# A change to a kernel

A Trainium2 kernel in raw Bass for eight cores. Each change is traced through the code before it is run; then its result is given, and at the end why.

## The inputs

From the reference program:

~~~python
kernel_name = 'mk_macaron_d2_jaxref_r8_9ea596'
~~~

The reference program's inputs, by name, type and shape, before any split over the cores:

~~~text
L0_attn_x: float32 [32, 256, 128]
L0_attn_w_qkv: float32 [384, 128]
L0_attn_w_proj: float32 [128, 128]
L0_attn_b_proj: float32 [128]
L0_ffn_W_r: float32 [128, 128]
L0_ffn_W_k: float32 [128, 128]
L0_ffn_W_v: float32 [128, 128]
L0_ffn_mu_r: float32 [128]
L0_ffn_mu_k: float32 [128]
L1_attn_W_qkv: float32 [128, 3072]
L1_attn_b_qkv: float32 [3072]
L1_attn_W_out: float32 [1024, 128]
L1_attn_b_out: float32 [128]
L1_ffn_weight: float32 [128, 128]
L1_ffn_alpha: float32 [1]
L1_ffn_bias: float32 [128]
~~~

## The kernel

This version passes the check below. Parts that the changes do not touch are left out, as marked.

~~~python
from contextlib import ExitStack
import numpy as np
import concourse.bass as bass
import concourse.mybir as mybir
from concourse.bass_utils import run_bass_kernel_spmd
F32 = mybir.dt.float32
F32R = mybir.dt.float32r
ALU = mybir.AluOpType
ACT = mybir.ActivationFunctionType
AX_X = mybir.AxisListType.X
CORES = 8
BATCH, S, C = 32, 256, 128
NB = BATCH // CORES
P = 128
J = S // P
H, D = 16, 64
HD = H * D
PAIRS = H // 2
# ... lines 19 to 21 left out
VW = 96
# ... lines 23 to 28 left out
HOP, CHAIN = 0.43, 0.36
AGAIN = 3.3
# ... lines 31 to 36 left out
def wait(eng, sem, value):
    if value > 0:
        eng.wait_ge(sem, value)
class Pair:
    def __init__(self, n):
        self.n = n
        self.b, self.pr = divmod(n, PAIRS)
        self.slot = n % 2
# ... lines 45 to 47 left out
    def exists(self):
        return 0 <= self.n < NB * PAIRS
def macaron_kernel(nc, x_in, w_qkv0, w_proj0, b_proj0, W_r, W_k, W_v, mu_r, mu_k,
                   W_qkv1, b_qkv1, W_out1, b_out1, w_tern, alpha, bias_tern, pos_t, x_out):
    ctx = ExitStack()
    with ctx:
        def sb(name, shape, dt=F32):
            return ctx.enter_context(nc.sbuf_tensor(name, shape, dt))
        def sem(name):
            return ctx.enter_context(nc.semaphore(name))
        def sems(prefix, names):
            return {n: sem(f"{prefix}_{n}") for n in names.split()}
        x = sb("x", [P, NB, J, C])
        ident, ones = sb("ident", [P, P]), sb("ones", [P, P])
# ... lines 62 to 66 left out
        FR, FK, FV, WQ, WK, WV, WP, TW = range(8)
# ... lines 68 to 79 left out
        WORK = 8 * S
        work = sb("work", [P, NB, WORK])
        def tile(at, count):
            return work[:, :, at * S:(at + count) * S]
# ... lines 84 to 89 left out
        wout = sb("wout", [P, PAIRS, C])
        bqkv = sb("bqkv", [P, 3, PAIRS])
        bqk = bqkv[:, 0:2]
        bv_row = sb("bv_row", [1, C])
        pos = sb("pos", [P, S])
        x_hi, x_lo = sb("x_hi", [P, NB, S], F32R), sb("x_lo", [P, NB, S], F32R)
        qk_parts = sb("qk_parts", [P, 2, 4, PAIRS, S], F32R)
        q_twice, k_ones = qk_parts[:, :, 0], qk_parts[:, :, 1]
        k_parts, q_rest = qk_parts[:, :, 2], qk_parts[:, :, 3]
        k_sum = sb("k_sum", [P, 2, S])
        v1 = sb("v1", [P, J, H, VW])
        nm1 = sb("nm1", [P, 2, 2 * J])
        m_rows = sb("m_rows", [2 * J, 2, P], F32R)
        p1 = sb("p1", [P, 2, 2, J, S])
        rden1 = sb("rden1", [P, 2, 2, J])
        outputs = sb("outputs", [P, 4 * HD])
        o1 = outputs[:, 0:J * HD].rearrange("p (j h d) -> p j h d", j=J, h=H)
        o1T = outputs[:, J * HD:J * HD + PAIRS * S].rearrange("p (i t) -> p i t", i=PAIRS)
        w1_raw = outputs[:, 0:3 * HD]
        banks = [ctx.enter_context(nc.psum_tensor(f"bank{i}", [P, 512], F32)) for i in range(8)]
        def halves(b, w=C):
            return banks[b][:, 0:J * w].rearrange("p (j c) -> p j c", j=J)
# ... lines 112 to 125 left out
        def setup_sync(sp):
# ... lines 127 to 140 left out
            for half in range(2):
                sp.dma_start(pos[half * D:(half + 1) * D, :], pos_t).then_inc(u["attn1_b_loaded"], 16)
# ... lines 143 to 146 left out
            for par, row in ((0, D), (1, 0)):
                sp.dma_start(k_ones[row:row + 1, par].bitcast(F32).rearrange("o i (h c) -> o (i h) c", c=P),
                             ones[0:PAIRS * J, :]).then_inc(u["ones_rows"], 16)
# ... lines 150 to 153 left out
        def setup_pool(pool):
            pool.memset(ident[:, :], 0.0).then_inc(u["ident_zeroed"], 1)
            pool.wait_ge(u["ident_zeroed"], 1)
            pool.affine_select(out=ident[:, :], in_=ident[:, :], compare_op=ALU.not_equal, fill=1.0, base=0,
# ... lines 158 to 162 left out
        def zeros_pool(par):
            def run(pool):
                pool.memset(k_ones[:, par].bitcast(F32), 0.0).then_inc(u["attn1_zeroed"], 1)
            return run
        def setup_pe(pe):
            for _ in range(WARM_UP):
                pe.transpose(banks[MU_BANK][:, 0:P], ident[:, :], ident[:, :])
            pe.wait_ge(u["ffn_w_loaded"], 16 * 5)
            pe.transpose(banks[MU_BANK][:, 0:2], mu_rows[:, :], ident[0:2, 0:2]).then_inc(u["mu_ready"], 1)
            pe.transpose(banks[FR_BANK][:, 0:P], w_raw[:, FR, :], ident[:, :]).then_inc(u["ffn_wT_ready"], 1)
            for i, k in enumerate((FK, FV)):
                mm = pe.transpose(banks[FKV_BANK][:, i * P:(i + 1) * P], w_raw[:, k, :], ident[:, :])
            mm.then_inc(u["ffn_wT_ready"], 1)
        def zeros_dve(dve):
            dve.memset(q_rest[:, 0].bitcast(F32), 0.0).then_inc(u["attn1_zeroed"], 1)
        def zeros_act(act):
            act.wait_ge(u["consts_ready"], N_CONSTS)
            act.activation(q_rest[:, 1].rearrange("p i (h c) -> p (i h) c", c=P),
                           ones[:, :].unsqueeze(1).to_broadcast([P, PAIRS * J, P]), ACT.Copy,
                           scale=0.0).then_inc(u["attn1_zeroed"], 1)
        def setup_dve(dve):
            dve.wait_ge(u["mu_ready"], 1)
            dve.tensor_copy(mu[:, 0:2], banks[MU_BANK][:, 0:2]).then_inc(u["mu_ready"], 1)
            dve.tensor_scalar(mu[:, 2:4], banks[MU_BANK][:, 0:2], -1.0, 1.0, ALU.mult, ALU.add).then_inc(u["mu_ready"], 1)
            dve.wait_ge(u["mu_ready"], 3)
            dve.wait_ge(u["ffn_wT_ready"], 1)
            for out, share in ((wT[:, FR, :], mu[:, 0:1]), (wr_prev[:, :], mu[:, 2:3])):
                dve.tensor_scalar(out, banks[FR_BANK][:, 0:P], share, None, ALU.mult).then_inc(u["ffn_w_ready"], 1)
        def setup_act(act):
            act.wait_ge(u["mu_ready"], 3)
            act.wait_ge(u["ffn_wT_ready"], 2)
            for out, share in ((wT[:, FK, :], mu[:, 1:2]), (wk_prev[:, :], mu[:, 3:4])):
                act.activation(out, banks[FKV_BANK][:, 0:P], ACT.Copy, scale=share).then_inc(u["ffn_w_ready"], 1)
            act.activation(wT[:, FV, :], banks[FKV_BANK][:, P:2 * P], ACT.Copy, scale=0.25).then_inc(u["ffn_w_ready"], 1)
        N_FFN_W = 5
        def late_setup_pe(pe):
            pe.wait_ge(u["attn0_w_loaded"], 16 * 2)
            pe.matmul(banks[ATTN0_BANK][:, 0:P], w_raw[:, WQ, :], w_raw[:, WK, :], start=True, stop=True)
            for i, k in enumerate((WV, WP)):
                mm = pe.transpose(banks[ATTN0_BANK][:, (i + 1) * P:(i + 2) * P], w_raw[:, k, :], ident[:, :])
            mm.then_inc(u["attn0_wT_ready"], 1)
            pe.wait_ge(u["mu_ready"], 3)
            pe.wait_ge(u["tern_w_loaded"], 16 * 2)
            pe.transpose(banks[TERN_BANK][:, 0:P], w_raw[:, TW, :], ident[:, :]).then_inc(u["tern_wT_ready"], 1)
            pe.wait_ge(u["tern_abs"], 1)
            pe.matmul(banks[TERN_BANK][:, P:P + 1], ones[:, :], tern[:, 0:1], start=True, stop=True
                      ).then_inc(u["tern_sum"], 1)
        def late_setup_act(act):
            at = banks[ATTN0_BANK]
            act.wait_ge(u["attn0_wT_ready"], 1)
            act.activation(w_A[:, :], at[:, 0:P], ACT.Copy, scale=ATTN0_SCALE).then_inc(u["attn0_w_ready"], 1)
            act.copy(wT[:, WV:WP + 1, :].rearrange("p k c -> p (k c)"), at[:, P:3 * P]).then_inc(u["attn0_w_ready"], 1)
        def tern_abs_dve(dve):
            dve.wait_ge(u["tern_w_loaded"], 16 * 2)
            dve.tensor_reduce(tern[:, 0:1], w_raw[:, TW, :], AX_X, ALU.add,
                              apply_absolute_value=True).then_inc(u["tern_abs"], 1)
        def late_setup_dve(dve):
            at = banks[TERN_BANK]
# ... lines 221 to 245 left out
        def w1_hi_act(i):
            def run(act):
                cols, (hi, _) = w1_piece(i)
                act.wait_ge(u["attn1_w_loaded"], 16)
                act.copy(hi, w1_raw[:, cols]).then_inc(u["w1_hi"], 1)
# ... lines 251 to 257 left out
        def v_ones_pool(pool):
            pool.memset(v1[:, :, :, D:VW], 1.0).then_inc(u["v_ones"], 1)
        def bqkv_pe(pe):
            pe.wait_ge(u["ffn_w_ready"], N_FFN_W)
            pe.wait_ge(u["attn1_b_loaded"], 16 * 4)
            pe.transpose(banks[BQKV_BANK][:, 0:3 * PAIRS], bqkv_rows[:, :],
                         ident[0:3 * PAIRS, 0:3 * PAIRS]).then_inc(u["bqkv_T_ready"], 1)
        def bqkv_act(act):
            act.wait_ge(u["bqkv_T_ready"], 1)
            act.copy(bqkv[:, :, :].rearrange("p z i -> p (z i)"),
                     banks[BQKV_BANK][:, 0:3 * PAIRS]).then_inc(u["bqk_ready"], 1)
        def bv_row_pe(pe):
            pe.wait_ge(u["bqk_ready"], 1)
            for i in range(PAIRS):
                mm = pe.matmul(banks[BQKV_BANK][0:1, P:2 * P], bqkv[:, 2, i:i + 1], wout[:, i, :],
                               start=(i == 0), stop=(i == PAIRS - 1))
            mm.then_inc(u["bv_row_ready"], 1)
        def bv_row_act(act):
            act.wait_ge(u["bv_row_ready"], 1)
            act.copy(bv_row[:, :], banks[BQKV_BANK][0:1, P:2 * P]).then_inc(u["bv_row_copied"], 1)
        def bout_pe(pe):
            pe.wait_ge(u["bv_row_copied"], 1)
            pe.matmul(banks[BQKV_BANK][:, P:2 * P], ones[0:1, :], bv_row[:, :], start=True, stop=True
                      ).then_inc(u["bv_rows_ready"], 1)
        def bout_dve(dve):
            dve.wait_ge(u["bias_loaded"], 16 * 3)
            dve.wait_ge(u["bv_rows_ready"], 1)
            dve.tensor_tensor(bout_b[:, :], bout_b[:, :], banks[BQKV_BANK][:, P:2 * P],
                              ALU.add).then_inc(u["bout_ready"], 1)
        LN = "stats moments var_ready rstd xn_ready t_ready"
        LN_PLAN = (("dve", "stats", 0.4), ("dve", "moments", 0.15), ("pool", "deviation", 0.96),
                   ("dve", "normalise", 0.51), ("pe", "turn", 0.22))
# ... lines 290 to 311 left out
        def turn_tokens(pe, q, s, out):
            for j in range(J):
                pe.wait_ge(q["xn_ready"], J * s + j + 1)
                mm = pe.transpose(out[:, j, :], xn[:, s, j, :], ident[:, :])
            mm.then_inc(q["t_ready"], 1)
        def bank_a(s):
            return banks[2 * s][:, 0:S]
        def bank_b(s):
            return banks[2 * s + 1][:, 0:S]
        def ffn_layer(q, before):
            first = before is None
            PLAN = LN_PLAN + (("act", "turned", 0.27), ("pe", "keys", 0.85), ("pe", "gates", 0.85, SIDE),
                              ("act", "relu", 0.27), ("act", "square", 0.31), ("act", "gate", 0.27, SIDE),
                              ("pe", "values", 0.43), ("dve", "branch", 0.34), ("dve", "update", 0.34))
            def pe(eng, step, s):
                if step == "turn":
# ... lines 328 to 330 left out
                elif step == "keys":
# ... lines 332 to 334 left out
                    eng.matmul(bank_a(s), wT[:, FK, :], xT[:, s, 1:1 + S], start=True, stop=False)
                    eng.matmul(bank_a(s), wk_prev[:, :], xT[:, s, 0:S], start=False, stop=True).then_inc(q["k_ready"], 1)
                elif step == "gates":
# ... lines 338 to 341 left out
                    for j in range(J):
                        eng.matmul(two(bank_b(s))[:, j, :], xT[:, s, 1 + j::J], wT[:, FR, :], start=True, stop=False)
                        mm = eng.matmul(two(bank_b(s))[:, j, :], xT[:, s, j:S:J], wr_prev[:, :], start=False, stop=True)
                    mm.then_inc(q["r_ready"], 1)
                elif step == "values":
                    eng.wait_ge(q["kact_ready"], s + 1)
                    for j in range(J):
                        mm = eng.matmul(two(bank_a(s))[:, j, :], kact[:, s, j::J], wT[:, FV, :], start=True, stop=True)
                    mm.then_inc(q["kv_ready"], 1)
            def act(eng, step, s):
                if step == "turned":
                    eng.wait_ge(q["t_ready"], s + 1)
                    eng.copy(in_order(xT[:, s, 1:1 + S]), two(bank_a(s))).then_inc(q["xT_ready"], 1)
# ... lines 355 to 363 left out
            def dve(eng, step, s):
                if step == "stats":
                    if not first:
                        eng.wait_ge(before["updated"], s + 1)
# ... lines 368 to 374 left out
                elif step == "normalise":
# ... lines 376 to 383 left out
                elif step == "update":
                    eng.wait_ge(q["branch_ready"], s + 1)
                    eng.tensor_tensor(x_flat[:, s, :], x_flat[:, s, :], branch[:, s, :],
                                      ALU.add).then_inc(q["updated"], 1)
# ... lines 388 to 390 left out
        def attn0_layer(q, before):
            PLAN = LN_PLAN + BIAS_PLAN + (
                ("act", "turned", 0.27), ("pe", "queries", 0.43), ("pe", "values", 0.43, SIDE), ("act", "queries", 0.27),
                ("act", "values", 0.27, SIDE), ("pe", "scores", 0.85), ("dve", "maxima", 0.6), ("act", "exp", 0.9),
                ("pe", "turn probs", 0.43), ("act", "turned probs", 0.48), ("dve", "denominators", 0.1, SIDE),
                ("pe", "weigh", 0.85), ("act", "divide", 0.32), ("pe", "project", 0.43), ("dve", "update", 0.34))
            def pe(eng, step, s):
                A, B = 2 * s, 2 * s + 1
                if step == "turn":
                    turn_tokens(eng, q, s, two(bank_a(s)))
                elif step == "queries":
# ... lines 402 to 404 left out
                    eng.matmul(bank_b(s), w_A[:, :], xT[:, s, 1:1 + S], start=True, stop=True).then_inc(q["xA_ready"], 1)
                elif step == "values":
                    for c in range(J):
                        mm = eng.matmul(two(bank_a(s))[:, c, :], xT[:, s, 1 + c * P:1 + (c + 1) * P], wT[:, WV, :],
                                        start=True, stop=True)
                    mm.then_inc(q["v_ready"], 1)
                elif step == "scores":
                    eng.wait_ge(q["xA_copied"], s + 1)
                    for j in range(J):
                        mm = eng.matmul(halves(B, S)[:, j, :], xA[:, s, j * P:(j + 1) * P], xT[:, s, 1:1 + S],
                                        start=True, stop=True)
                    mm.then_inc(q["s_ready"], 1)
                elif step == "turn probs":
                    eng.wait_ge(q["v_copied"], s + 1)
                    for j in range(J):
                        eng.wait_ge(q["exp_ready"], J * s + j + 1)
                        for c in range(J):
                            mm = eng.transpose(halves(A, S)[:, c, j * P:(j + 1) * P],
                                               prob[:, s, j * S + c * P:j * S + (c + 1) * P], ident[:, :])
                    mm.then_inc(q["pT_ready"], 1)
                elif step == "weigh":
                    eng.wait_ge(q["pT_copied"], s + 1)
                    for j in range(J):
                        for c in range(J):
                            mm = eng.matmul(two(bank_b(s))[:, j, :], probT[:, s, c * S + j * P:c * S + (j + 1) * P],
                                            v0[:, s, c * P:(c + 1) * P], start=(c == 0), stop=(c == J - 1))
                    mm.then_inc(q["o_ready"], 1)
                elif step == "project":
                    eng.wait_ge(q["o_copied"], J * (s + 1))
                    for j in range(J):
                        mm = eng.matmul(two(bank_b(s))[:, j, :], orow[:, s, j * C:(j + 1) * C], wT[:, WP, :],
                                        start=True, stop=True)
                    mm.then_inc(q["y_ready"], 1)
            def act(eng, step, s):
                A, B = 2 * s, 2 * s + 1
                if step == "turned":
                    eng.wait_ge(q["t_ready"], s + 1)
                    eng.copy(in_order(xT[:, s, 1:1 + S]), two(bank_a(s))).then_inc(q["xT_ready"], 1)
                elif step == "queries":
                    eng.wait_ge(q["xA_ready"], s + 1)
                    eng.copy(xA[:, s, :], bank_b(s)).then_inc(q["xA_copied"], 1)
                elif step == "values":
                    eng.wait_ge(q["v_ready"], s + 1)
                    eng.copy(v0[:, s, :], bank_a(s)).then_inc(q["v_copied"], 1)
                elif step == "exp":
                    eng.wait_ge(q["max_ready"], s + 1)
                    for j in range(J):
                        eng.activation(prob[:, s, j * S:(j + 1) * S], halves(B, S)[:, j, :], ACT.Exp,
                                       bias=nmax0[:, s, j:j + 1],
                                       accum_out=den0[:, s, j:j + 1]).then_inc(q["exp_ready"], 1)
                elif step == "turned probs":
                    eng.wait_ge(q["pT_ready"], s + 1)
                    eng.copy(probT[:, s, :], banks[A][:, :]).then_inc(q["pT_copied"], 1)
                elif step == "divide":
                    eng.wait_ge(q["den_ready"], s + 1)
                    eng.wait_ge(q["o_ready"], s + 1)
                    for j in range(J):
                        eng.activation(two(orow[:, s, :])[:, j], two(bank_b(s))[:, j], ACT.Copy,
                                       scale=rden0[:, s, j:j + 1]).then_inc(q["o_copied"], 1)
            def dve(eng, step, s):
                if step == "stats":
                    eng.wait_ge(before["updated"], s + 1)
# ... lines 467 to 469 left out
                elif step == "normalise":
                    ln_normalise(eng, q, s)
                elif step == "maxima":
                    eng.wait_ge(q["s_ready"], s + 1)
                    eng.tensor_reduce(nmax0[:, s, :], halves(2 * s + 1, S), AX_X, ALU.max,
                                      negate=True).then_inc(q["max_ready"], 1)
                elif step == "denominators":
                    eng.wait_ge(q["exp_ready"], J * (s + 1))
                    eng.reciprocal(rden0[:, s, :], den0[:, s, :]).then_inc(q["den_ready"], 1)
                elif step == "update":
                    eng.wait_ge(q["y_ready"], s + 1)
                    eng.wait_ge(q["bias_added"], s + 1)
                    eng.tensor_tensor(x_flat[:, s, :], x_flat[:, s, :], bank_b(s), ALU.add).then_inc(q["updated"], 1)
# ... lines 483 to 490 left out
        def tern_layer(q, before):
            PLAN = LN_PLAN + BIAS_PLAN + (("act", "turned", 0.27), ("pe", "project", 0.43), ("dve", "update", 0.34))
            def pe(eng, step, s):
                if step == "turn":
                    turn_tokens(eng, q, s, two(bank_a(s)))
                elif step == "project":
# ... lines 497 to 499 left out
                    for j in range(J):
                        mm = eng.matmul(two(bank_b(s))[:, j, :], xT[:, s, 1 + j * P:1 + (j + 1) * P], wT[:, TW, :],
                                        start=True, stop=True)
                    mm.then_inc(q["y_ready"], 1)
            def act(eng, step, s):
                eng.wait_ge(q["t_ready"], s + 1)
                eng.copy(xT[:, s, 1:1 + S], bank_a(s)).then_inc(q["xT_ready"], 1)
            def dve(eng, step, s):
                if step == "stats":
                    eng.wait_ge(before["updated"], s + 1)
# ... lines 510 to 512 left out
                elif step == "normalise":
                    ln_normalise(eng, q, s)
                elif step == "update":
                    eng.wait_ge(q["y_ready"], s + 1)
                    eng.wait_ge(q["bias_added"], s + 1)
                    eng.tensor_tensor(x_flat[:, s, :], x_flat[:, s, :], bank_b(s), ALU.add).then_inc(q["updated"], 1)
# ... lines 519 to 526 left out
        def split_layer(q, before):
# ... lines 528 to 530 left out
            def act(eng, step, s):
                eng.wait_ge(q["t_ready"], s + 1)
                eng.copy(x_hi[:, s, :], bank_a(s)).then_inc(q["x_hi_ready"], 1)
            def dve(eng, step, s):
                if step == "stats":
                    eng.wait_ge(before["updated"], s + 1)
# ... lines 537 to 539 left out
                elif step == "normalise":
                    ln_normalise(eng, q, s)
                elif step == "low":
                    eng.wait_ge(q["x_hi_ready"], s + 1)
                    eng.tensor_tensor(x_lo[:, s, :], bank_a(s), x_hi[:, s, :].bitcast(F32),
                                      ALU.subtract).then_inc(q["x_lo_ready"], 1)
# ... lines 546 to 553 left out
        FFN = LN + " xT_ready k_ready r_ready relu_ready gate_ready kact_ready kv_ready branch_ready updated"
        f_a, f_c = sems("fa", FFN), sems("fc", FFN)
        a_b = sems("ab", LN + " bias_added xT_ready xA_ready v_ready xA_copied v_copied s_ready "
                              "max_ready exp_ready pT_ready pT_copied den_ready o_ready o_copied y_ready updated")
        t_d = sems("td", LN + " bias_added xT_ready y_ready updated")
        s_e = sems("se", LN + " bias_added x_hi_ready x_lo_ready")
        t_f = sems("tf", LN + " bias_added xT_ready y_ready updated")
        layer_sems = (f_a, a_b, f_c, t_d, s_e)
        layers = (ffn_layer(f_a, None), attn0_layer(a_b, f_a), ffn_layer(f_c, a_b), tern_layer(t_d, f_c),
                  split_layer(s_e, t_d))
        q = sems("b", "k_ready q_ready q_hi_ready q_lo_ready k_sum_ready k_hi_ready k_lo_ready v_ready v_copied "
                      "max_scored max_ready mT_ready mT_copied scores_ready exp_ready pv_ready rden_ready o_copied "
                      "oT_ready oT_copied y_ready updated")
# ... lines 567 to 573 stand in the diff
        TG = PAIRS // 2
        SPLIT_Q, MAXIMA, SCORES, WEIGH_ODD = 1, 3, 5, 6
        MISC_USES = [(0, 0, "output", 2, 2), (0, 1, "turn", 0, 1), (1, 1, "values", 0, 0), (2, 0, "turn", 1, 1),
                     (2, 1, "tern turn", 0, 2), (3, 0, "values", 1, 0), (3, 1, "tern project", 0, 2),
                     (4, 0, "turn", 2, 1), (5, 0, "values", 2, 0), (6, 0, "turn", 3, 1), (6, 1, "values", 3, 0),
                     (7, 0, "output", 0, 1), (7, 1, "output", 1, 1)]
        OUT_LAST = 2
        LAST_OUTPUT = {(4, 1): (0, 1, 2), (5, 1): (3, 4, 5), (7, 0): (6, 7)}
        def last_output(t, place):
            return LAST_OUTPUT.get((t.pr, place)) if t.b == NB else None
# ... lines 584 to 586 left out
        LAST_STEP = (NB + 1) * PAIRS + 3
# ... lines 588 to 593 left out
        def misc_use(t, place):
            for pr, at, what, part, back in MISC_USES:
                if (pr, at) == (t.pr, place) and in_misc(what, t.b - back):
                    return what, part, t.b - back
            return None
        def misc_before(t, place):
            at = [use[:2] for use in MISC_USES].index((t.pr, place)) + len(MISC_USES) * t.b
# ... lines 601 to 604 left out
                    return what, part, b - back
            return None
        KEYS, KEY_PARTS, QUERIES, MAXIMA_OF, VALUES, WEIGHTS, SPLITS, BIASES = range(NB, NB + 8)
        CHAINS = NB + 8
        chain_plan = [[(at, *planned) for at, layer in enumerate(layers) for planned in layer["plan"]] for _ in range(NB)]
        chain_plan.append([(n, *planned) for n in range(EARLY_PAIRS) for planned in (
            ("pe", "keys", 0.33), ("dve", "sums", 0.4))])
        chain_plan.append([(n, *planned) for n in range(EARLY_PAIRS) for planned in (
            ("act", "split keys", 0.61), ("pool", "rest of keys", 1.6))])
# ... lines 614 to 620 stand in the diff
        chain_plan.append([(0, *planned) for planned in (
            ("dve", tern_abs_dve, 0.2), ("pe", late_setup_pe, 0.6), ("act", late_setup_act, 0.5),
            ("dve", late_setup_dve, 1.7), ("pool", late_setup_pool, 0.6), ("pool", zeros_pool(1), 1.75))])
        chain_plan.append([(i, *planned) for i in range(PIECES) for planned in (
            ("act", w1_hi_act(i), 0.52),
            ("dve", w1_lo(i), 0.6, SIDE) if i in DVE_PIECES else ("pool", w1_lo(i), 1.23, SIDE))])
        chain_plan.append([(0, *planned) for planned in (
            ("pe", bqkv_pe, 0.1), ("act", bqkv_act, 0.1), ("pe", bv_row_pe, 0.9), ("act", bv_row_act, 0.15),
            ("pe", bout_pe, 0.2), ("dve", bout_dve, 0.2), ("pool", v_ones_pool, 0.9))])
        END = len(layers) - 1
        made = [(SPLITS, PIECES - 1, HOP), (BIASES, 0, HOP)]
        after = {(KEYS, 0, "keys"): [(0, END, HOP)] + made, (QUERIES, 0, "queries"): [(0, END, HOP)] + made,
                 (VALUES, 1, "misc 1"): [(1, END, HOP)] + made, (2, 0, "turn"): [(WEIGHTS, 0, HOP)],
                 (0, 1, "queries"): [(WEIGHTS, 0, HOP)], (3, 0, "gates"): [(BIASES, 0, HOP)],
                 (0, END, "bias"): [(BIASES, 0, HOP)]}
        for n in range(EARLY_PAIRS):
# ... lines 637 to 643 stand in the diff
        ready = [*STARTS] + [0.0] * 5 + [*LOADED]
        ended = {}
        def could_begin(s):
            layer, engine, step = chain_plan[s][place[s]][:3]
            hop = 0.0 if last[s] is None else CHAIN if last[s] == engine else HOP
            begin = max(free[engine], ready[s] + hop)
            if (s, layer, step) == (0, 0, "keys"):
                begin = max(begin, FIRST_WEIGHTS)
            for chain, at, us in after.get((s, layer, step), ()):
# ... lines 653 to 664 left out
            place[s] += 1
            if place[s] == len(chain_plan[s]) or chain_plan[s][place[s]][0] != layer:
                ended[s, layer] = begin + us
        def run_chains(eng, name, pair_part=None):
            for _, s, at, step in chain_steps[name]:
                if s < NB:
                    layers[at][name](eng, step, s)
                elif s < WEIGHTS:
# ... lines 673 to 680 stand in the diff
                    eng.wait_ge(s_e["x_lo_ready"], t.b + 1)
                wait(eng, q["k_sum_ready"] if z else q["q_lo_ready"], t.n if z else 2 * t.n)
                cols = slice(t.pr * P, (t.pr + 1) * P)
                out = banks[K_BANK if z else Q_BANK][:, 0:S]
                eng.matmul(out, wqk_hi[:, z, cols], x_hi[:, t.b, :], start=True, stop=False)
# ... lines 686 to 713 stand in the diff
                for c in range(J):
                    keys = slice(c * P, (c + 1) * P)
                    out = halves(S_BANK[par], S)[:, c, :]
                    eng.matmul(out, k_parts[:, par, t.pr, keys], q_twice[:, par, t.pr, :], start=True, stop=False)
                    mm = eng.matmul(out, k_ones[:, par, t.pr, keys], q_rest[:, par, t.pr, :], start=False, stop=True)
                mm.then_inc(q["scores_ready"], 1)
            def weigh(t, par):
                if t.n == 0 and par == 0:
                    eng.wait_ge(s_e["x_lo_ready"], NB)
                    eng.wait_ge(u["v_ones"], 1)
                eng.wait_ge(q["exp_ready"], 2 * t.n + par + 1)
# ... lines 725 to 734 stand in the diff
                for i in pairs:
                    mm = eng.matmul(out, o1T[:, i, j * P:(j + 1) * P], wout[:, i, :],
                                    start=(i == 0), stop=(i == PAIRS - 1))
                return mm
            def misc(t, place):
                pairs = last_output(t, place)
                if pairs:
                    eng.wait_ge(q["oT_copied"], TG * (NB - 1) + pairs[-1] // 2 + 1)
                    eng.wait_ge(q["q_lo_ready"], 2 * NB * PAIRS)
                    eng.wait_ge(q["k_sum_ready"], NB * PAIRS)
                    for j in range(J):
                        mm = output(pairs, j, banks[LAST_BANK[j]][:, 0:C])
                        if pairs[-1] == PAIRS - 1:
                            mm.then_inc(q["y_ready"], 1)
# ... lines 749 to 753 left out
                if before is None:
                    eng.wait_ge(s_e["x_lo_ready"], MISC // 2 + 1)
                else:
# ... lines 757 to 759 left out
                    elif last == "turn":
                        eng.wait_ge(q["oT_copied"], last_b * TG + last_part + 1)
                    elif last == "tern turn":
                        eng.wait_ge(t_f["xT_ready"], last_b + 1)
                    elif last == "tern project":
                        eng.wait_ge(t_f["updated"], last_b + 1)
                    elif last_part == OUT_LAST:
                        eng.wait_ge(q["updated"], last_b + 1)
                if what == "values":
                    g, j = part // J, part % J
                    cols = slice(g * HG * D, (g + 1) * HG * D)
                    toks = slice(j * P, (j + 1) * P)
                    out = banks[MISC][:, :]
# ... lines 773 to 776 left out
                elif what == "turn":
                    eng.wait_ge(q["o_copied"], b * PAIRS + 2 * (part + 1))
                    for i in range(2):
                        for j in range(J):
                            at = 4 * part + 2 * i
                            mm = eng.transpose(banks[MISC][:, (i * J + j) * P:(i * J + j + 1) * P],
                                               o1[:, j, at:at + 2, :].rearrange("p h d -> p (h d)"), ident[:, :])
                    mm.then_inc(q["oT_ready"], 1)
                elif what == "output":
                    if part == 0:
                        eng.wait_ge(q["oT_copied"], TG * (b + 1))
                    j, pairs = ((0, (0, 1, 2, 3)), (0, (4, 5, 6, 7)), (1, range(PAIRS)))[part]
                    mm = output(pairs, j, halves(MISC)[:, j, :])
                    if part == OUT_LAST:
                        mm.then_inc(q["y_ready"], 1)
                elif what == "tern turn":
                    if b == NB - 1:
                        for _ in range(KEEP_WARM):
                            eng.transpose(banks[S_BANK[0]][:, 0:P], ident[:, :], ident[:, :])
                    turn_tokens(eng, t_f, b, halves(MISC))
                else:
                    eng.wait_ge(t_f["xT_ready"], b + 1)
                    for j in range(J):
                        mm = eng.matmul(halves(MISC)[:, j, :], xT[:, b, 1 + j * P:1 + (j + 1) * P], wT[:, TW, :],
                                        start=True, stop=True)
# ... lines 802 to 809 stand in the diff
                    if t.n == 0:
                        eng.wait_ge(u["w1_lo"], PIECES)
                    project(t, 1)
                elif name == "queries" and t.exists:
                    project(t, 0)
                elif name in ("misc 0", "misc 1"):
                    misc(t, int(name[-1]))
                elif name == "scores" and b.exists:
                    scores(b, 0)
                    scores(b, 1)
                elif name == "weigh even" and b.exists:
                    weigh(b, 0)
# ... lines 822 to 828 stand in the diff
                eng.wait_ge(q["scores_ready"], 2 * t.n + par + 1)
                wait(eng, q["pv_ready"], 2 * (t.n - 2) + par + 1)
                eng.activation(p1[:, t.slot, par, :, :], halves(S_BANK[par], S), ACT.Exp,
                               scale=ATTN1_SCALE).then_inc(q["exp_ready"], 1)
            def misc(t, place):
                use = misc_use(t, place)
                if use is None:
                    return
                what, part, b = use
                if what == "values":
                    g, j = part // J, part % J
                    eng.wait_ge(q["v_ready"], b * VG + part + 1)
                    wait(eng, q["pv_ready"], (b - 1) * H + (g + 1) * HG)
                    eng.copy(v1[:, j, g * HG:(g + 1) * HG, 0:D],
                             banks[MISC][:, :].rearrange("p (h d) -> p h d", d=D)).then_inc(q["v_copied"], 1)
                elif what == "turn":
                    eng.wait_ge(q["oT_ready"], b * TG + part + 1)
                    wait(eng, q["y_ready"], b)
                    eng.copy(o1T[:, 2 * part:2 * part + 2, :], halves(MISC, S)).then_inc(q["oT_copied"], 1)
                elif what == "tern turn":
                    eng.wait_ge(t_f["t_ready"], b + 1)
                    eng.copy(xT[:, b, 1:1 + S], banks[MISC][:, 0:S]).then_inc(t_f["xT_ready"], 1)
            def part(name, t):
                b, m = t.back(SCORES), t.back(MAXIMA)
# ... lines 853 to 859 stand in the diff
                    exp(b, 0)
                    exp(b, 1)
                elif name == "split keys" and t.exists:
                    if t.n == 0:
                        eng.wait_ge(u["attn1_zeroed"], 4)
                    eng.wait_ge(q["k_sum_ready"], t.n + 1)
                    for par in range(2):
                        r = HALF[par]
                        eng.copy(k_ones[r, par, t.pr, :], k_sum[r, t.slot, :]).then_inc(q["k_hi_ready"], 1)
                elif name == "queries" and t.exists:
                    if t.n == 0:
                        eng.wait_ge(u["bqk_ready"], 1)
                    eng.wait_ge(q["q_ready"], t.n + 1)
                    for par in range(2):
                        r = HALF[par]
                        eng.activation(q_twice[r, par, t.pr, :], banks[Q_BANK][r, 0:S], ACT.Identity,
                                       bias=bqk[r, 0, t.pr:t.pr + 1]).then_inc(q["q_hi_ready"], 1)
            return part
        ACT_PARTS = ("misc 0", "exp", "turned maxima", "queries", "misc 1", "split keys")
        def attn1_dve(eng):
# ... lines 880 to 896 stand in the diff
                    eng.wait_ge(s_e["bias_added"], NB)
                    for j in range(J):
                        eng.wait_ge(q["y_ready"], NB - 1 + j + 1)
                        eng.tensor_tensor(x[:, NB - 1, j], x[:, NB - 1, j], banks[LAST_BANK[j]][:, 0:C],
                                          ALU.add).then_inc(q["updated"], 1)
                    for j in range(J):
                        eng.wait_ge(q["updated"], NB - 1 + j + 1)
                        eng.bn_stats(stats[:, NB - 1, j, :], x[:, NB - 1, j, :]).then_inc(t_f["stats"], 1)
# ... lines 905 to 909 left out
                if what == "output" and part == OUT_LAST:
                    eng.wait_ge(q["y_ready"], b + 1)
                    eng.wait_ge(s_e["bias_added"], b + 1)
                    eng.tensor_tensor(x[:, b], x[:, b], halves(MISC), ALU.add).then_inc(q["updated"], 1)
                    eng.wait_ge(q["updated"], b + 1)
                    ln_stats(eng, t_f, b)
                    ln_moments(eng, t_f, b)
                elif what == "tern project":
                    eng.wait_ge(t_f["y_ready"], b + 1)
                    eng.wait_ge(t_f["bias_added"], b + 1)
                    eng.tensor_tensor(x[:, b], x[:, b], halves(MISC), ALU.add).then_inc(t_f["updated"], 1)
            def part(name, t):
                h, m, w = t.back(SPLIT_Q), t.back(MAXIMA), t.back(WEIGH_ODD)
                if name in ("maxima 0", "maxima 1") and m.exists:
                    reduce(m, int(name[-1]))
                elif name == "split queries" and h.exists:
                    if h.n == 0:
                        eng.wait_ge(u["attn1_zeroed"], 4)
                    for par in range(2):
                        r = HALF[par]
                        eng.wait_ge(q["q_hi_ready"], 2 * h.n + par + 1)
                        eng.scalar_tensor_tensor(out=q_rest[r, par, h.pr, :], in0=banks[Q_BANK][r, 0:S],
                                                 scalar=bqk[r, 0, h.pr:h.pr + 1],
                                                 in1=q_twice[r, par, h.pr, :].bitcast(F32),
                                                 op0=ALU.add, op1=ALU.subtract).then_inc(q["q_lo_ready"], 1)
                elif name in ("misc 0", "misc 1"):
                    misc(t, int(name[-1]))
                elif name == "sums" and t.exists:
# ... lines 938 to 940 left out
                    eng.wait_ge(q["k_ready"], t.n + 1)
                    wait(eng, q["k_lo_ready"], 2 * (t.n - 1))
                    wait(eng, q["k_hi_ready"], 2 * (t.n - 1))
                    eng.scalar_tensor_tensor(out=k_sum[:, t.slot, :], in0=banks[K_BANK][:, 0:S],
                                             scalar=bqk[:, 1, t.pr:t.pr + 1], in1=pos[:, :], op0=ALU.add,
                                             op1=ALU.add).then_inc(q["k_sum_ready"], 1)
                elif name == "norm" and w.exists:
                    norm(w)
                elif name == "normalise" and t.pr == NORMALISE_AT and 0 <= t.b - 2 < NB:
                    ln_normalise(eng, t_f, t.b - 2)
            return part
        DVE_PARTS = ("maxima 0", "split queries", "maxima 1", "misc 0", "normalise", "sums", "norm", "misc 1")
        def rest_of_keys(eng, t):
            for par in range(2):
                r = HALF[par]
                eng.wait_ge(q["k_hi_ready"], 2 * t.n + par + 1)
                wait(eng, q["k_lo_ready"], 2 * t.n + par)
                eng.tensor_tensor(k_parts[r, par, t.pr, :], k_sum[r, t.slot, :],
                                  k_ones[r, par, t.pr, :].bitcast(F32), ALU.subtract).then_inc(q["k_lo_ready"], 1)
        def early_pool(eng):
            def part(name, t):
                before = chain_steps["pool"][:[what for _, *what in chain_steps["pool"]].index([KEY_PARTS, t.n, name])]
                _, s, at, step = before[-1]
# ... lines 964 to 971 left out
        def attn1_pool(eng):
            eng.wait_ge(s_e["bias_added"], NB)
            for n in range(LAST_STEP + 1):
                t = Pair(n)
                if t.exists and n >= EARLY_PAIRS:
                    rest_of_keys(eng, t)
                early, late = misc_use(t, 0), misc_use(t, 1)
                splits = 2 * min(t.n + 1, NB * PAIRS)
                normed = NB - 1 if PAIRS - 1 in (last_output(t, 0) or ()) else None
# ... lines 981 to 986 left out
                if late and late[0] == "tern turn":
# ... lines 988 to 990 left out
        def attn1_sync(eng):
            for n in range(LAST_STEP + 1):
                t = Pair(n)
                h, m = t.back(SPLIT_Q), t.back(MAXIMA)
                if h.exists:
                    for par in range(2):
                        r, o = HALF[par], HALF[1 - par]
                        eng.wait_ge(q["q_hi_ready"], 2 * h.n + par + 1)
                        eng.wait_ge(q["k_hi_ready"], 2 * h.n + par + 1)
                        eng.dma_start(qk_parts[o, par, 0:3:2, h.pr, :].bitcast(F32),
                                      qk_parts[r, par, 0:2, h.pr, :].bitcast(F32)
                                      ).then_inc(again_placed[h.pr % 4], 16)
                if m.exists:
                    eng.wait_ge(q["mT_copied"], m.n + 1)
                    for par, row in ((0, D), (1, 0)):
                        eng.dma_start(q_rest[row:row + 1, par, m.pr, :].bitcast(F32)
                                      .rearrange("o (j p) -> o j p", j=J),
                                      m_rows[par * J:(par + 1) * J, m.slot, :].bitcast(F32)
                                      ).then_inc(m_placed[m.slot], 16)
                use = misc_use(t, 1)
                if use and use[0] == "tern project":
                    eng.wait_ge(t_f["updated"], use[2] + 1)
                    eng.dma_start(xout_v[:, use[2], :], x_flat[:, use[2], :]).then_inc(stored, 16)
# ... lines 1014 to 1025 left out
        def _(pe):
# ... lines 1027 to 1030 left out
            run_pairs("pe", PE_PARTS, pair_part)
# ... lines 1032 to 1040 left out
        def _(dve):
# ... lines 1042 to 1044 left out
            run_pairs("dve", DVE_PARTS, pair_part)
# ... lines 1046 to 1048 left out
def position_table():
    positions = np.arange(S, dtype=np.float32)[:, None]
    div = np.exp(np.arange(0, D, 2, dtype=np.float32) * np.float32(-(np.log(10000.0) / D)))
    table = np.zeros((S, D), np.float32)
    table[:, 0::2] = np.sin(positions * div)
    table[:, 1::2] = np.cos(positions * div)
    return np.ascontiguousarray(table.reshape(P, J, D).transpose(2, 1, 0).reshape(D, S))
def build_program(arrays):
    nc = bass.Bass("TRN2", target_bir_lowering=False)
    args = [nc.dram_tensor(name, shape, dt, kind="ExternalInput").ap() for name, shape, dt in arrays]
    args.append(nc.dram_tensor("out", (NB, S, C), F32, kind="ExternalOutput").ap())
# ... lines 1060 to 1069 left out
~~~

## The check

Each version is built for the chip and then run in the instruction-level simulator with its race detector on. The run must end, and the outputs must be finite and agree with the reference within bounds. A version can fail by a data race, a semaphore race, a deadlock, NaN or inf, wrong values, a read of memory that it has not written, or a refusal by the build. The simulator fills memory that was never written with NaN and refuses most reads of bytes that still belong to an earlier tile.

## Change 1, to the kernel above

~~~diff
--- before.py
+++ after.py
@@ -567,7 +567,7 @@
         m_placed = [sem(f"b_m_placed{i}") for i in range(2)]
         again_placed = [sem(f"b_again_placed{i}") for i in range(4)]
         stored = sem("x_stored")
-        Q_BANK, K_BANK, MAX_BANK, MISC, S_BANK, O_BANK = 0, 1, 2, 3, (4, 5), (6, 7)
+        Q_BANK, K_BANK, MAX_BANK, MISC, S_BANK, O_BANK = 0, 1, (2, 7), 3, (4, 5), 6
         LAST_BANK = (Q_BANK, K_BANK)
         HALF = (slice(0, D), slice(D, P))
         VG = J * G
@@ -614,7 +614,7 @@
         chain_plan.append([(n, *planned) for n in range(EARLY_PAIRS) for planned in (
             ("dve", "split queries", 0.79), ("pe", "queries", 0.33), ("act", "queries", 0.72)) if n or planned[0] != "dve"])
         chain_plan.append([(n, *planned) for n in range(MAXIMA, MAXIMA + EARLY_MAXIMA) for planned in (
-            ("pe", "maxima 0", 0.43), ("dve", "maxima 0", 0.6), ("pe", "maxima 1", 0.43), ("dve", "maxima 1", 0.6),
+            ("pe", "maxima", 0.5), ("dve", "maxima 0", 0.65), ("dve", "maxima 1", 0.65),
             ("pe", "turn maxima", 0.11), ("act", "turned maxima", 0.2))])
         chain_plan.append([(n, engine, f"misc {at}", 0.65) for n in range(EARLY_VALUES) for at in range(2)
                            if misc_use(Pair(n), at) for engine in ("pe", "act")])
@@ -637,7 +637,8 @@
             after[KEY_PARTS, n, "split keys"] = [(KEYS, n, HOP)]
             if n >= 2:
                 after[KEYS, n, "sums"] = [(KEY_PARTS, n - 2, HOP)]
-            after[MAXIMA_OF, n + MAXIMA, "maxima 0"] = [(1, END, HOP), (KEY_PARTS, n, HOP), (QUERIES, n, AGAIN)]
+            after[MAXIMA_OF, n + MAXIMA, "maxima"] = [(1, END, HOP), (3, END - 1, HOP), (KEY_PARTS, n, HOP),
+                                                      (QUERIES, n, HOP)]
         chain_steps = {name: [] for name in ("pe", "act", "dve", "pool")}
         free = dict.fromkeys(chain_steps, 0.0)
         place, last = [0] * CHAINS, [None] * CHAINS
@@ -673,8 +674,8 @@
                     pair_part(step, Pair(at))
                 else:
                     step(eng)
-        def o_pair(slot):
-            return banks[O_BANK[slot]][:, 0:2 * J * VW].rearrange("p (h j w) -> p h j w", h=2, j=J)
+        def o_pair():
+            return banks[O_BANK][:, 0:2 * J * VW].rearrange("p (h j w) -> p h j w", h=2, j=J)
         def attn1_pe(eng):
             def project(t, z):
                 if z == 1 and t.pr == 0:
@@ -686,28 +687,33 @@
                 eng.matmul(out, wqk_hi[:, z, cols], x_lo[:, t.b, :], start=False, stop=False)
                 eng.matmul(out, wqk_lo[:, z, cols], x_hi[:, t.b, :], start=False,
                            stop=True).then_inc(q["k_ready"] if z else q["q_ready"], 1)
-            def row_max(t, par):
+            def row_max(t):
+                if t.n == 0:
+                    eng.wait_ge(s_e["x_lo_ready"], MAX_BANK[0] // 2 + 1)
+                    eng.wait_ge(t_d["updated"], MAX_BANK[1] // 2 + 1)
+                eng.wait_ge(q["q_hi_ready"], 2 * (t.n + 1))
+                eng.wait_ge(q["k_hi_ready"], 2 * (t.n + 1))
+                wait(eng, q["max_ready"], 2 * t.n)
+                wait(eng, q["mT_copied"], t.n)
+                for j in range(J):
+                    for par in range(2):
+                        r = HALF[par]
+                        mm = eng.matmul(halves(MAX_BANK[par], S)[:, j, :], q_twice[r, par, t.pr, j * P:(j + 1) * P],
+                                        k_ones[r, par, t.pr, :], start=True, stop=True)
+                        if j == J - 1:
+                            mm.then_inc(q["max_scored"], 1)
+            def turn_maxima(t):
+                eng.wait_ge(q["max_ready"], 2 * (t.n + 1))
+                eng.transpose(banks[MAX_BANK[0]][0:2 * J, 0:P], nm1[:, t.slot, :], ident[:, :]).then_inc(q["mT_ready"], 1)
+            def scores(t, par):
+                if t.n == 0:
+                    eng.wait_ge(s_e["x_lo_ready"], S_BANK[par] // 2 + 1)
                 if t.n == 0 and par == 0:
-                    eng.wait_ge(s_e["x_lo_ready"], MAX_BANK // 2 + 1)
                     eng.wait_ge(u["attn1_zeroed"], 4)
                     eng.wait_ge(u["ones_rows"], 16 * 2)
                 if par == 0:
                     eng.wait_ge(again_placed[t.pr % 4], 32 * (2 * t.b + t.pr // 4 + 1))
                     eng.wait_ge(q["k_lo_ready"], 2 * (t.n + 1))
-                    wait(eng, q["mT_copied"], t.n)
-                else:
-                    eng.wait_ge(q["max_ready"], 2 * t.n + 1)
-                for j in range(J):
-                    mm = eng.matmul(halves(MAX_BANK, S)[:, j, :], q_twice[:, par, t.pr, j * P:(j + 1) * P],
-                                    k_parts[:, par, t.pr, :], start=True, stop=True)
-                mm.then_inc(q["max_scored"], 1)
-            def turn_maxima(t):
-                eng.wait_ge(q["max_ready"], 2 * (t.n + 1))
-                eng.transpose(banks[MAX_BANK][0:2 * J, 0:P], nm1[:, t.slot, :], ident[:, :]).then_inc(q["mT_ready"], 1)
-            def scores(t, par):
-                if t.n == 0:
-                    eng.wait_ge(s_e["x_lo_ready"], S_BANK[par] // 2 + 1)
-                if par == 0:
                     eng.wait_ge(m_placed[t.slot], 32 * (t.n // 2 + 1))
                     eng.wait_ge(q["q_lo_ready"], 2 * (t.n + 1))
                 wait(eng, q["exp_ready"], 2 * t.n + par - 1)
@@ -725,10 +731,10 @@
                 if par == 0:
                     if t.pr % PG == 0:
                         eng.wait_ge(q["v_copied"], t.b * VG + J * (t.pr // PG + 1))
-                    wait(eng, q["o_copied"], t.n - 1)
+                    wait(eng, q["o_copied"], t.n)
                 for j in range(J):
                     for c in range(J):
-                        mm = eng.matmul(o_pair(t.slot)[:, par, j, :], p1[:, t.slot, par, c, j * P:(j + 1) * P],
+                        mm = eng.matmul(o_pair()[:, par, j, :], p1[:, t.slot, par, c, j * P:(j + 1) * P],
                                         v1[:, c, 2 * t.pr + par, :], start=(c == 0), stop=(c == J - 1))
                 mm.then_inc(q["pv_ready"], 1)
             def output(pairs, j, out):
@@ -802,8 +808,8 @@
                     mm.then_inc(t_f["y_ready"], 1)
             def part(name, t):
                 m, b, w = t.back(MAXIMA), t.back(SCORES), t.back(WEIGH_ODD)
-                if name in ("maxima 0", "maxima 1") and m.exists:
-                    row_max(m, int(name[-1]))
+                if name == "maxima" and m.exists:
+                    row_max(m)
                 elif name == "turn maxima" and m.exists:
                     turn_maxima(m)
                 elif name == "keys" and t.exists:
@@ -822,7 +828,7 @@
                 elif name == "weigh odd" and w.exists:
                     weigh(w, 1)
             return part
-        PE_PARTS = ("maxima 0", "weigh odd", "misc 0", "maxima 1", "scores", "keys", "queries", "turn maxima",
+        PE_PARTS = ("maxima", "weigh odd", "misc 0", "scores", "keys", "queries", "turn maxima",
                     "misc 1", "weigh even")
         def attn1_act(eng):
             def exp(t, par):
@@ -853,7 +859,7 @@
                 if name == "turned maxima" and m.exists:
                     eng.wait_ge(q["mT_ready"], m.n + 1)
                     wait(eng, m_placed[m.slot], 32 * (m.n // 2))
-                    eng.copy(m_rows[:, m.slot, :], banks[MAX_BANK][0:2 * J, 0:P]).then_inc(q["mT_copied"], 1)
+                    eng.copy(m_rows[:, m.slot, :], banks[MAX_BANK[0]][0:2 * J, 0:P]).then_inc(q["mT_copied"], 1)
                 elif name in ("misc 0", "misc 1"):
                     misc(t, int(name[-1]))
                 elif name == "exp" and b.exists:
@@ -880,17 +886,17 @@
             def norm(t):
                 eng.wait_ge(q["pv_ready"], 2 * (t.n + 1))
                 wait(eng, q["o_copied"], t.n - 1)
-                eng.reciprocal(rden1[:, t.slot, :, :], o_pair(t.slot)[:, :, :, D]).then_inc(q["rden_ready"], 1)
+                eng.reciprocal(rden1[:, t.slot, :, :], o_pair()[:, :, :, D]).then_inc(q["rden_ready"], 1)
                 eng.wait_ge(q["rden_ready"], t.n + 1)
                 wait(eng, q["oT_ready"], (t.b - 1) * TG + t.pr // 2 + 1)
                 eng.tensor_tensor(o1[:, :, 2 * t.pr:2 * t.pr + 2, :].rearrange("p j h d -> p h j d"),
-                                  o_pair(t.slot)[:, :, :, 0:D],
+                                  o_pair()[:, :, :, 0:D],
                                   rden1[:, t.slot, :, :].unsqueeze(3).to_broadcast([P, 2, J, D]),
                                   ALU.mult).then_inc(q["o_copied"], 1)
             def reduce(t, par):
                 eng.wait_ge(q["max_scored"], 2 * t.n + par + 1)
                 wait(eng, q["mT_ready"], t.n - 1)
-                eng.tensor_reduce(nm1[:, t.slot, par * J:(par + 1) * J], halves(MAX_BANK, S), AX_X, ALU.max,
+                eng.tensor_reduce(nm1[:, t.slot, par * J:(par + 1) * J], halves(MAX_BANK[par], S), AX_X, ALU.max,
                                   negate=True).then_inc(q["max_ready"], 1)
             def misc(t, place):
                 if PAIRS - 1 in (last_output(t, place) or ()):
~~~

### Trace

1. The diff, hunk by hunk.
   - Banks: `MAX_BANK` becomes (2, 7) and `O_BANK` becomes 6.
   - Early chain plan: one PE step "maxima", with two DVE steps kept.
   - `after`: the key is renamed, (3, END - 1) is added, and `AGAIN` becomes `HOP` for QUERIES.
   - `o_pair` loses its slot.
   - `row_max` does both heads on 64-row operands `q_twice[r]` and `k_ones[r]`. Its waits on `again_placed` and `k_lo_ready` move into `scores`, with `attn1_zeroed` and `ones_rows`.
   - `weigh` waits `o_copied` >= t.n.
   - Part names, `PE_PARTS`, the ACT copy, `norm` and `reduce` follow the new banks.

2. Is the new matmul legal, and is its value usable? Operands start at partition 0 or 64, with K = 64, M = 128, N = 256. Two outputs of 256 fp32 fill one 2 KiB bank. Par 0 writes bank 2 and par 1 writes bank 7, so the two row tiles never share a bank, which the Trainium skill's PSUM page requires. The result is the maximum of q_hi·k_hi alone. It is only a softmax shift that enters through the ones row and cancels in `norm`. Legal and numerically harmless.

3. Who writes those bytes? `q_twice[r]` comes from ACT "queries" and `k_ones[r]` from ACT "split keys". `row_max` waits `q_hi_ready` and `k_hi_ready` at 2*(n+1), which cover both heads. For n = 0 that is 2 and 2. The rewrites for n+8 need PE projections n+8, queued behind `row_max(n)` and `scores(n)`. Closed.

4. Bank 2 and bank 7 reuse. For n = 0 the waits are `s_e["x_lo_ready"]` >= 2 and `t_d["updated"]` >= 4; the latter is the DVE read of `bank_b(3)`, bank 7. For n = 5, `max_ready` >= 10 covers both old reductions and `mT_copied` >= 5 covers the transpose in bank 2. `turn_maxima(5)` waits `max_ready` >= 12 before overwriting. `max_scored` rises once at j = 1, par 0, then at j = 1, par 1, matching 2n+1 and 2n+2; the PE completes matmuls in order. Closed.

5. One O bank: can PE and DVE collide or lock up? At step 12, "weigh odd" does pair 6, then "weigh even" does pair 7 and waits `o_copied` >= 7. That value comes from `norm(6)` at DVE step 12, which needs `pv_ready` >= 14. The DVE parts before it need PE maxima 9, keys 12 and earlier work, all queued on the PE before "weigh even". At n = 0 the wait is absent and `x_lo_ready` >= NB covers bank 6. No cycle and no simultaneous access.

6. Early chain: the PE step "maxima" dispatches to `row_max(m)`, and both DVE names still exist. Its constraints name the ends of KEY_PARTS n, QUERIES n and layer 3 of chain 3, matching the new waits. The helper that skips early parts is left out.

7. The moved wait: who increments `again_placed`? SP at step k handles h = k-1 and issues two DMAs, each `.then_inc(again_placed[h.pr % 4], 16)`. Pair n and pair n+4 share a semaphore. For n = 0 the wait is 32*(0+0+1) = 32, and for n = 4 it is 64. Can pair 4 increment before the wait for pair 0 is over?

8. With the old code, `row_max(0)` at PE step 3 held that wait. Pair 4's DMA needs `q_hi_ready` >= 9, which comes from ACT after PE "queries" of pair 4 at step 4. PE order put the wait first, so the reuse distance of four was covered.

9. With the new code the wait is in `scores(0)`. `SCORES` is 5, so it runs at PE step 5. At step 4, `PE_PARTS` runs "queries" for pair 4, hence `q_ready` reaches 5, ACT raises `q_hi_ready` to 9 and 10, and SP at step 5 issues pair 4's DMAs on `again_placed[0]`. None of this waits for `scores(0)`. Early execution of "queries" can only bring them forward.

10. Does another edge make pair 0's DMAs complete before pair 4's are issued?
    - SP waits on `q_hi_ready`, `k_hi_ready`, `mT_copied` and `t_f["updated"]`, never on `again_placed`.
    - `mT_copied` follows `row_max`, which now waits only for ACT-produced parts and bank reuse.
    - `k_hi_ready` follows `k_sum_ready`; DVE "sums" waits `k_lo_ready` and `k_hi_ready`, which Pool and ACT raise without waiting for the copy.
    - ACT "turned maxima" waits `m_placed[m.slot]`. That is a different semaphore; it orders slot reuse for `m_placed` only. The skill's DMA page says completion is not FIFO per issuing engine, so a finished `m_placed` DMA, of two partitions and few engines, does not prove an earlier `again_placed` DMA, of 64 partitions and more engines, complete.
    - ACT "exp" at step 4 has b = -1, so it holds nothing back.

    No edge remains.

11. Middle trip, n = 10: pr = 2, b = 1, semaphore 2, wait 32*(2+0+1) = 96. Pair 14 shares semaphore 2 and its "queries" runs at PE step 14, while `scores(10)` is at step 15. `scores(9)` at step 14 waits semaphore 1 only. Last reuse: n = 27 and n = 31, with queries at step 31 and `scores(27)` at step 32. The same gap is present throughout.

12. Consequence: the wait for 32 can be met by part of pair 0's sixteen-fold increments plus part of pair 4's. The skill's DMA page describes this hazard for two DMAs in flight on one semaphore. `scores(0)` might then read `q_twice[o]` or `k_parts[o]` before the copy lands. The missing data edge is a result of the same ambiguous count.

13. Other moved waits: `attn1_zeroed` and `ones_rows` stand before the first full-height reads in `scores(0, 0)`, and `k_lo_ready` >= 2*(n+1) stands before `k_parts` is read. `m_placed` keeps its distance-two protection through ACT. Closed.

14. Weighing: banks, operand legality, numerics and progress all hold. The fault found is `again_placed`, four semaphores with the wait now two steps later than before, so increments of pair n+4 are unordered with the wait for pair n. That ordering is absent on every schedule even if the values happen to be right. The forecast is a semaphore race reported by the detector, with a data race as its less likely label.

Verdict before the run: it fails with a semaphore race (chance of passing: 7 in 100).

### Result

The version failed with a semaphore race.

~~~text
SemaphoreRace: SP (I-98) increments semaphore 237:b_again_placed0 from 32 to 48 and is not ordered after PE (I-1133)'s wait for it >= 32, which can be met by SP (I-68) (incremented it to 16), SP (I-71) (incremented it to 32) and also by SP (I-71) (incremented it to 32) and this update: on hardware the wait may pass after either.
~~~

## Trying a fix

Step 9 found it: `scores(0)` holds PE I-1133's wait for 32; SP I-68 and I-71 are pair 0's copies, I-98 pair 4's first, 32 to 48. Waiting for pair n's copies before pair n+4's "queries" orders the reuse and keeps `row_max` free of the copy.

~~~diff
--- before.py
+++ after.py
@@ -818,4 +818,5 @@
                     project(t, 1)
                 elif name == "queries" and t.exists:
+                    wait(eng, again_placed[t.pr % 4], 32 * (t.n // 4))
                     project(t, 0)
                 elif name in ("misc 0", "misc 1"):
~~~

Pair 4's copies follow its queries, which now follow a PE wait for 32. The wait left in `scores(0)` may see 48, but those increments are ordered after the ones it counts. For pair 31 the new count is 224, pair 27's total. SP issues pair n-4's copies at step n-3 without needing PE step n, so no cycle appears. The remaining risk is a fault hidden behind this one, or left-out early scheduling. Chance of passing: 82 in 100.

The patched version passed the check.

The run confirms that the added wait orders the reuse in the simulator; the patched version was not run on a chip. It cures the fault with four semaphores kept. It gives up an overlap: the PE holds pair n+4's "queries", and what follows them, until pair n's copies land, one step before `scores(n)` needs them. Pairs 28 to 31 rely on the waits in `scores`. No other printed place shows the slip.

## Why change 1 failed

The rule is the one that step 12 used: two DMAs in flight on one semaphore can fill the count before the first has landed. A later increment is harmless if it is ordered after the wait, or after the increments that the wait counted.

Before the change, `row_max` took the wait one step ahead of the next user's "queries", which protected these lines. Without it a chip could read `q_twice[o]` or `k_parts[o]` stale (not run).

The trace in hindsight. The forecast was right. Steps 7 to 10 decided it. Recounted, the 32 and 64 of step 7, the 9 of step 8 and the 96 of step 11 all hold, as do the bank waits of 2 and 4 in step 4.

Step 6 and the remark on early execution in step 9 rested on left-out lines, the helper and the size of `EARLY_PAIRS`.

The patched version keeps banks (2, 7) and 6, the 64-row maxima and the single O bank, so the closures of steps 2 to 4 stand in the simulator. It also keeps `PE_PARTS` and `DVE_PARTS` as step 5 traced them, with `norm` behind `sums`, and its run ended, so that order makes progress there with the new wait in place. The stale read of step 12 was not run.

To carry over. When a wait on a DMA semaphore shared round-robin moves to a later pipeline stage, compare its new lag with the reuse distance, and look for an edge from that wait, or from the increments it counts, to the next user's DMA issue.
